# A change to a kernel

A Trainium2 kernel in raw Bass. Each change is traced through the code before it is run; then its result is given, and at the end why.

## The inputs

From the reference program:

~~~python
kernel_name = 'mk_decoder_postln_d1_seqx_r8_61fc00'
~~~

The reference program's inputs, by name, type and shape:

~~~text
x: float32 [4, 256, 256]
ctx_1024: float32 [4, 256, 128]
L0_attn_weight_qkv: float32 [3072, 256]
L0_attn_weight_proj: float32 [256, 2048]
L0_xattn_in_proj_w: float32 [256, 128]
L0_xattn_conv_w: float32 [256, 1, 4]
L0_xattn_conv_b: float32 [256]
L0_xattn_x_proj_w: float32 [40, 256]
L0_xattn_dt_proj_w: float32 [256, 8]
L0_xattn_dt_proj_b: float32 [256]
L0_xattn_A_log: float32 [256, 16]
L0_xattn_D: float32 [256]
L0_ffn_W_up: float32 [256, 256]
L0_ffn_W_down: float32 [256, 256]
L0_ffn_W_gate: float32 [8, 256]
L0_ffn_W_expert: float32 [256, 256]
~~~

## The kernel

This version passes the check below. Parts that the changes do not touch are left out, as marked.

~~~python
from contextlib import ExitStack
import concourse.bass as bass
from concourse import mybir
ALU = mybir.AluOpType
ACT = mybir.ActivationFunctionType
AX = mybir.AxisListType
F32 = mybir.dt.float32
F16 = mybir.dt.float16
BF16 = mybir.dt.bfloat16
I32 = mybir.dt.int32
P = 128
B, S, HID = 4, 256, 256
NH, NKV, D = 16, 4, 128
QPG = NH // NKV
GW = (QPG + 2) * D
NG = B * NKV
T = B * S
KT = HID // P
DM, NS, DC, DTR = 128, 16, 4, 8
DT = 256 // P
NE = 8
# ... lines 22 to 27 stand in the diff
Y_OUT = 1.0 / 256.0
MASKED = -3.0e38
SMALL = 0.01
def batch_group(i):
    return (i // NKV, i % NKV) if isinstance(i, int) else ((i >> 2) & 3, i & 3)
def decoder_kernel(nc, xT, x, wqkvT, wpT, ctxT, inT, conv_w, conv_b, xprojT, dtT, dt_b, A_log, D_skip,
                   upT, downT, gateT, expert, out):
    bc_rows = nc.dram_tensor("bc_rows", (2 * NS, T), F32, kind="Internal").ap()
    with ExitStack() as ctx:
        def sb(name, shape, dt=F32):
            return ctx.enter_context(nc.sbuf_tensor(name, shape, dt))
        def sem(name):
            return ctx.enter_context(nc.semaphore(name))
        xT_f = sb("xT_f", [P, KT, T])
        xT_hi = sb("xT_hi", [P, KT, T], F16)
# ... lines 43 to 49 left out
        resid = sb("resid", [P, B * KT, HID])
# ... lines 51 to 62 left out
        ident = sb("ident", [P, P])
# ... lines 64 to 68 left out
        cb = sb("cb", [P, DT])
        xp_w = sb("xp_w", [P, DT, DTR + 2 * NS])
        dt_w = sb("dt_w", [DTR, 2 * P])
        dtb = sb("dtb", [P, DT])
        a_mat = sb("a_mat", [P, DT, NS])
        d_col = sb("d_col", [P, DT])
        u = sb("u", [P, DT, T])
        dt = sb("dt", [P, DT, T])
        du = sb("du", [P, DT, T])
        y_acc = sb("y_acc", [P, DT, T])
        decay = sb("decay", [P, DT, T])
        drive = sb("drive", [P, DT, T])
        h_st = sb("h_st", [P, DT, B * (S + DC - 1)])
        b_row = sb("b_row", [P, T])
        c_row = sb("c_row", [P, 2, T])
# ... lines 84 to 96 stand in the diff
        top_s = sb("top_s", [P, 2 * B, 1])
        top_r = sb("top_r", [P, 2 * B, 1])
        rw = sb("rw", [P, 2 * B, 2])
        rw_sum = sb("rw_sum", [P, 2 * B, 1])
        ctx_sb = du[:, 0, :]
        x_pad = h_st[:].rearrange("p j (b l) -> p j b l", b=B)
        wq_flat = wqkv_f[:].rearrange("p k n -> p (k n)")
        z_silu = wq_flat[:, 0:2048].rearrange("p (t n) -> p t n", n=HID)
        gated = wq_flat[:, 2048:4096].rearrange("p (t n) -> p t n", n=HID)
        x2T = wq_flat[:, 4096:6144].rearrange("p (k t) -> p k t", k=KT)
        wp_flat = wp_f[:].rearrange("p h n -> p (h n)")
# ... lines 108 to 114 stand in the diff
        ps_pt = [bank[5], bank[6]]
        x_loaded, x_rest_loaded = sem("x_loaded"), sem("x_rest_loaded")
        wq0_loaded, wq1_loaded, wq_loaded = sem("wq0_loaded"), sem("wq1_loaded"), sem("wq_loaded")
        wp0_loaded, wp_loaded = sem("wp0_loaded"), sem("wp_loaded")
        ctx_loaded, cw_loaded, scanw_loaded, late_loaded = sem("ctx_loaded"), sem("cw_loaded"), sem("scanw_loaded"), sem("late_loaded")
        bc_stored, b_loaded, c_loaded, out_stored = sem("bc_stored"), sem("b_loaded"), sem("c_loaded"), sem("out_stored")
        pad_zeroed, consts, consts_b = sem("pad_zeroed"), sem("consts"), sem("consts_b")
        x_hi_done, x_lo_done, x_rest_lo = sem("x_hi_done"), sem("x_lo_done"), sem("x_rest_lo")
        wq_hi_done, wq_lo_done = sem("wq_hi_done"), sem("wq_lo_done")
        wp_hi_done, wp_lo_done = sem("wp_hi_done"), sem("wp_lo_done")
        in_done, pad_done, conv0_done, conv1_done, u_done = (sem("in_done"), sem("pad_done"), sem("conv0_done"),
                                                             sem("conv1_done"), sem("u_done"))
        xp_done, xdbl_done, dtp_done, dt_out = sem("xp_done"), sem("xdbl_done"), sem("dtp_done"), sem("dt_out")
        sp_exp, sp_ln, series0, a_exp, a_done = sem("sp_exp"), sem("sp_ln"), sem("series0"), sem("a_exp"), sem("a_done")
        series1, dt_log, dt_ready, du_done = sem("series1"), sem("dt_log"), sem("dt_ready"), sem("du_done")
        qk_ready, v_ready, qk_hi, qkv_out = sem("qk_ready"), sem("v_ready"), sem("qk_hi"), sem("qkv_out")
        scores_ready, max_done, exp_done = sem("scores_ready"), sem("max_done"), sem("exp_done")
        rsum_ready, probs_ready = sem("rsum_ready"), sem("probs_ready")
# ... lines 133 to 145 stand in the diff
            return bank[3 + unit if isinstance(i, int) and i == 0 else 3]
        block = ctx.enter_context(nc.Block())
        def loop(engine, start, end):
            return nc.Fori(start, end, engines=[engine], hint_back_edge=True)
        @block.sync
        def _(sp):
            xT_v = xT.rearrange("(k p) t -> p k t", p=P)
            wq_v = wqkvT.rearrange("(k p) n -> p k n", p=P)
            wp_v = wpT.rearrange("(h p) n -> p h n", p=P)
            sp.dma_start(ctx_sb, ctxT).then_inc(ctx_loaded, 16)
            sp.dma_start(in_w[:], inT).then_inc(ctx_loaded, 16)
            sp.dma_start(xT_f[:, :, 0:S], xT_v[:, :, 0:S]).then_inc(x_loaded, 16)
            sp.dma_start(wqkv_f[:, :, 0:GW], wq_v[:, :, 0:GW]).then_inc(wq0_loaded, 16)
            sp.dma_start(cw[:], conv_w.rearrange("(j p) k -> p j k", p=P)).then_inc(cw_loaded, 16)
            sp.dma_start(wqkv_f[:, :, GW:2 * GW], wq_v[:, :, GW:2 * GW]).then_inc(wq1_loaded, 16)
            sp.dma_start(wp_f[:, 0:QPG, :], wp_v[:, 0:QPG, :]).then_inc(wp0_loaded, 16)
            with nc.allow_non_contiguous_dma(reason="three short columns"):
                sp.dma_start(cb[:], conv_b.rearrange("(j p) -> p j", p=P)).then_inc(scanw_loaded, 16)
                sp.dma_start(dtb[:], dt_b.rearrange("(j p) -> p j", p=P)).then_inc(scanw_loaded, 16)
                sp.dma_start(d_col[:], D_skip.rearrange("(j p) -> p j", p=P)).then_inc(scanw_loaded, 16)
            sp.dma_start(xp_w[:], xprojT.rearrange("(j p) n -> p j n", p=P)).then_inc(scanw_loaded, 16)
            sp.dma_start(dt_w[:], dtT).then_inc(scanw_loaded, 16)
            sp.dma_start(a_mat[:], A_log.rearrange("(j p) n -> p j n", p=P)).then_inc(scanw_loaded, 16)
            sp.dma_start(wqkv_f[:, :, 2 * GW:], wq_v[:, :, 2 * GW:]).then_inc(wq_loaded, 16)
            sp.dma_start(wp_f[:, QPG:, :], wp_v[:, QPG:, :]).then_inc(wp_loaded, 16)
            sp.dma_start(xT_f[:, :, S:], xT_v[:, :, S:]).then_inc(x_rest_loaded, 16)
# ... lines 172 to 179 stand in the diff
            sp.dma_start(b_row[:], bc_rows[0:1, :].broadcast_to((P, T))).then_inc(b_loaded, 16)
            sp.dma_start(c_row[:, 0, :], bc_rows[NS:NS + 1, :].broadcast_to((P, T))).then_inc(c_loaded, 16)
            sp.wait_ge(c_loaded, 16)
            sp.dma_start(c_row[:, 1, :], bc_rows[NS + 1:NS + 2, :].broadcast_to((P, T))).then_inc(c_loaded, 16)
            with sp.Fori(1, NS - 2, 2) as n:
                for m in range(2):
                    sp.wait_ge(drive_ready, 2 * n + 2 * m)
                    sp.dma_start(b_row[:], bc_rows[bass.ds(n + m, 1), :].broadcast_to((P, T))).then_inc(b_loaded, 16)
                    sp.wait_ge(c_loaded, 16 * n + 16 * (m + 1))
                    sp.wait_ge(hc_ready, 2 * n + 2 * m)
                    sp.dma_start(c_row[:, m, :], bc_rows[bass.ds(n + (NS + 1 + m), 1), :].broadcast_to((P, T))
                                 ).then_inc(c_loaded, 16)
            sp.wait_ge(drive_ready, 2 * NS - 2)
            sp.dma_start(b_row[:], bc_rows[NS - 1:NS, :].broadcast_to((P, T))).then_inc(b_loaded, 16)
            out_v = out.rearrange("b (a p) n -> b p a n", p=P)
            for b in range(B):
                sp.wait_ge(y_ready, 2 * b + 2)
                sp.dma_start(out_v[b], res3[:, 2 * b:2 * b + 2, :]).then_inc(out_stored, 16)
            sp.wait_ge(out_stored, 16 * B)
        @block.tensor
        def _(pe):
            def products(o, lhs, rhs, start=True, stop=True, skip=False):
                n = len(lhs)
                for k in range(n):
                    (lh, ll), (rh, rl) = lhs[k], rhs[k]
# ... lines 205 to 208 left out
            def wq(g, off):
                return [(wqkv_hi[:, k, bass.ds(g * GW + off, D)], wqkv_lo[:, k, bass.ds(g * GW + off, D)]) for k in range(KT)]
            def xt(at, n):
                return [(xT_hi[:, k, bass.ds(at, n)], xT_lo[:, k, bass.ds(at, n)]) for k in range(KT)]
# ... lines 213 to 217 left out
            def k_unit(i):
                b, g = batch_group(i)
                products(ps_qkv(i, 2)[:, 0:S], wq(g, QPG * D), xt(b * S, S)).then_inc(qk_ready, 1)
# ... lines 221 to 296 left out
            def step(i, last=False, at=lambda place: None):
                transposes(i, 0)
                pe.wait_ge(qkv_out, 4 * i + 4)
                transposes(i, 1)
                at("q01")
                if not last:
                    q_unit(i + 1, 0)
                pv(i, 0)
                pv(i, 1)
                at("pv1")
                transposes(i, 2)
                transposes(i, 3)
                if not last:
                    pe.wait_ge(qkv_out, 4 * i + 5)
                    at("q23")
                    q_unit(i + 1, 1)
                at("pr01")
                project(i, 0)
                at("k")
                if not last:
                    pe.wait_ge(qkv_out, 4 * i + 6)
                    k_unit(i + 1)
                pv(i, 2)
                pv(i, 3)
                at("pv3")
                if not last:
                    pe.wait_ge(qkv_out, 4 * i + 7)
                    pe.wait_ge(exp_done, 4 * i + 4)
                    scores(i + 1)
                    at("v")
                    v_unit(i + 1)
                at("pr23")
                project(i, 1)
                at("end")
            def in_step0(place):
                if place == "q01":
                    pe.wait_ge(wq_lo_done, 2)
                elif place == "pr01":
                    pe.wait_ge(wp_lo_done, 1)
                elif place == "v":
                    pe.wait_ge(pt_out, QPG)
# ... lines 338 to 341 left out
                elif place == "end":
                    pe.wait_ge(xdbl_done, 2)
            def in_step1(place):
                if place == "q01":
                    pe.wait_ge(wq_lo_done, 3)
                elif place == "pr01":
                    pe.wait_ge(wp_lo_done, 2)
                elif place == "k":
# ... lines 350 to 410 stand in the diff
                act.wait_ge(in_done, 2 * j + c + 1)
                act.activation(x_pad[:, j, 2 * c:2 * c + 2, DC - 1:],
                               bank[4 + 2 * j + c][:].rearrange("p (b l) -> p b l", b=2), ACT.Copy).then_inc(pad_done, 1)
            def wq_high(g):
                w = slice(g * GW, (g + 1) * GW)
                act.activation(wqkv_hi[:, :, w], wqkv_f[:, :, w], ACT.Copy, scale=W_SCALE).then_inc(wq_hi_done, 1)
            act.wait_ge(x_loaded, 16)
            act.activation(xT_hi[:, :, 0:S], xT_f[:, :, 0:S], ACT.Copy).then_inc(x_hi_done, 1)
# ... lines 419 to 426 left out
            def qk_high(i, unit):
                act.wait_ge(qk_ready, 3 * i + unit + 1)
                o, n = ((q_hi[:, 0:512], 512), (q_hi[:, 512:1024], 512), (k_hi[:], 256))[unit]
                act.activation(o, ps_qkv(i, unit)[:, 0:n], ACT.Copy, scale=QK_OUT).then_inc(qk_hi, 1)
# ... lines 431 to 450 left out
            def scan_decay(n, j):
                act.wait_ge(scan_done, 2 * n + j + 1)
                act.activation(decay[:, j, :].rearrange("p (b l) -> p b l", b=B)[:, :, 1:],
                               dt[:, j, :].rearrange("p (b l) -> p b l", b=B)[:, :, 1:], ACT.Exp,
                               scale=a_mat[:, j, bass.ds(n, 1)]).then_inc(decay_ready, 1)
# ... lines 456 to 461 left out
            def step(i, slot, last=False):
                pt_copy(i, 0)
                pt_copy(i, 1)
                if not last:
                    qk_high(i + 1, 0)
                o_high(i, 0)
                pt_copy(i, 2)
                pt_copy(i, 3)
                if not last:
                    slot("q23")
                    qk_high(i + 1, 1)
                slot("k")
                if not last:
                    qk_high(i + 1, 2)
                slot("o")
                o_high(i, 1)
                if not last:
                    for h in range(QPG):
                        exps(i + 1, h)
                slot("end")
            def in_step0(slot):
# ... lines 483 to 487 left out
                if slot == "o":
                    act.wait_ge(conv0_done, DC)
                    act.activation(u[:, 0, :], decay[:, 0, :], ACT.Silu, bias=cb[:, 0:1]).then_inc(u_done, 1)
                    act.wait_ge(conv1_done, 2 * DC - 1)
                    act.activation(u[:, 1, :], decay[:, 1, :], ACT.Silu, bias=cb[:, 1:2]).then_inc(u_done, 1)
                if slot == "end":
                    for c in range(2):
                        act.wait_ge(xp_done, c + 1)
                        act.activation(xdbl[:, c * 512:(c + 1) * 512], bank[5 + c][0:DTR + 2 * NS, :],
                                       ACT.Copy).then_inc(xdbl_done, 1)
            def dt_copy(j, c):
                act.wait_ge(dtp_done, 2 * j + c + 1)
                w = slice(c * 512, (c + 1) * 512)
                act.activation(decay[:, j, w], bank[5 + c][:], ACT.Abs, bias=dtb[:, j:j + 1])
                act.activation(du[:, j, w], bank[5 + c][:], ACT.Relu, bias=dtb[:, j:j + 1]).then_inc(dt_out, 1)
            def soft_exp(j):
                act.wait_ge(dt_out, 2 * j + 2)
                act.activation(decay[:, j, :], decay[:, j, :], ACT.Exp, scale=-1.0).then_inc(sp_exp, 1)
            def soft_log(j):
                act.wait_ge(sp_exp, j + 1)
                act.activation(dt[:, j, :], decay[:, j, :], ACT.Ln, bias=1.0).then_inc(sp_ln, 1)
            def in_step1(slot):
                if slot == "k":
# ... lines 511 to 521 stand in the diff
                    soft_log(1)
                    act.preload_act_table(ACT.Exp)
            def in_step3(slot):
                if slot == "k":
                    act.wait_ge(a_done, 1)
# ... lines 527 to 529 left out
                scan_slots(0)(slot)
            def scan_slots(n):
                return lambda slot: scan_decay(n, "ko".index(slot)) if slot in "ko" else None
            step(0, in_step0)
            step(1, in_step1)
            step(2, in_step2)
            step(LAG, in_step3)
# ... lines 537 to 559 stand in the diff
            dve.tensor_tensor(xT_lo[:, :, 0:S], xT_f[:, :, 0:S], xT_hi[:, :, 0:S], ALU.subtract).then_inc(x_lo_done, 1)
            def wq_low(g):
                dve.wait_ge(wq_hi_done, g + 1)
                w = slice(g * GW, (g + 1) * GW)
                dve.scalar_tensor_tensor(out=wqkv_lo[:, :, w], in0=wqkv_f[:, :, w], scalar=W_SCALE, in1=wqkv_hi[:, :, w],
                                         op0=ALU.mult, op1=ALU.subtract).then_inc(wq_lo_done, 1)
            def wp_low(g):
                dve.wait_ge(wp_hi_done, g + 1)
                w = slice(g * QPG, (g + 1) * QPG)
                dve.scalar_tensor_tensor(out=wp_lo[:, w, :], in0=wp_f[:, w, :], scalar=W_SCALE, in1=wp_hi[:, w, :],
                                         op0=ALU.mult, op1=ALU.subtract).then_inc(wp_lo_done, 1)
            def conv_tap(k):
                acc = decay[:, 0, :].rearrange("p (b l) -> p b l", b=B)
                if k == 0:
# ... lines 574 to 576 left out
                    dve.tensor_scalar(acc, x_pad[:, 0, :, 0:S], cw[:, 0, 0:1], None, ALU.mult).then_inc(conv0_done, 1)
                else:
                    dve.wait_ge(conv0_done, k)
                    dve.scalar_tensor_tensor(out=acc, in0=x_pad[:, 0, :, k:k + S], scalar=cw[:, 0, k:k + 1], in1=acc,
                                             op0=ALU.mult, op1=ALU.add).then_inc(conv0_done, 1)
# ... lines 582 to 596 left out
            def normalise_probs(i, h):
                dve.wait_ge(exp_done, 4 * i + h + 1)
# ... lines 599 to 601 left out
                dve.tensor_scalar(e_sb[:, h, P:], e_sb[:, h, P:], rsum[:, h, 1:2], None, ALU.mult).then_inc(probs_ready, 1)
            def add_projection(i):
                dve.wait_ge(proj_done, 2 * i + 2)
                if not (isinstance(i, int) and i == 0):
                    dve.wait_ge(proj_added, i)
                r = resid[:, bass.ds(batch_group(i)[0] * 2, 2), :].rearrange("p a n -> p (a n)")
                dve.scalar_tensor_tensor(out=r, in0=ps_proj[:], scalar=Y_OUT, in1=r, op0=ALU.mult,
                                         op1=ALU.add).then_inc(proj_added, 1)
            def o_low(i, pair):
                dve.wait_ge(o_hi_done, 2 * i + pair + 1)
                dve.tensor_tensor(o_lo[:, 2 * pair:2 * pair + 2, :].rearrange("p h s -> p (h s)"), ps_o[:],
                                  o_hi[:, 2 * pair:2 * pair + 2, :].rearrange("p h s -> p (h s)"),
                                  ALU.subtract).then_inc(o_lo_done, 1)
            def scan(n, j):
# ... lines 616 to 622 stand in the diff
                dve.wait_ge(scan_done, 2 * n + j + 3)
                dve.wait_ge(c_loaded, 16 * n + 16)
                dve.tensor_tensor(h_st[:, j, 0:T], h_st[:, j, 0:T], c_row[:, bass.ds(n & 1, 1), :].rearrange("p a t -> p (a t)"),
                                  ALU.mult).then_inc(hc_ready, 1)
# ... lines 627 to 637 left out
            def step(i, slot, last=False):
                normalise_probs(i, 2)
                normalise_probs(i, 3)
                slot(0)
                if not last:
                    qkv_low(i + 1, 0)
                if not (isinstance(i, int) and i == 0):
                    add_projection(i - 1)
                o_low(i, 0)
                slot(1)
                if not last:
                    qkv_low(i + 1, 1)
                slot(2)
                if not last:
                    qkv_low(i + 1, 2)
                slot(3)
                o_low(i, 1)
                if not last:
                    row_max(i + 1)
                    normalise_probs(i + 1, 0)
                    v_copy(i + 1)
                    normalise_probs(i + 1, 1)
# ... lines 660 to 698 left out
            def in_step2(slot):
                if slot == 0:
                    series_of_tile0()
                if slot == 3:
                    softplus(0)
            def in_step3(slot):
                if slot == 1:
                    softplus(1)
                scan_slots(0)(slot)
            def scan_slots(n):
                def slot(s):
                    if s >= 2 or not (isinstance(n, int) and n == 0):
                        (scan, times_c)[s % 2](*((n - 1, 1) if s < 2 else (n, 0)))
                return slot
            step(0, in_step0)
            step(1, in_step1)
            step(2, in_step2)
# ... lines 716 to 764 stand in the diff
                dve.wait_ge(route_exp, b + 1)
                dve.tensor_tensor(top_s[:, two, :], top_e[:, two, 0:1], top_e[:, two, 1:2], ALU.add).then_inc(route, 1)
                dve.wait_ge(route, n + 4)
                dve.reciprocal(top_r[:, two, :], top_s[:, two, :]).then_inc(route, 1)
                dve.wait_ge(route, n + 5)
                dve.tensor_tensor(rw[:, two, :], top_e[:, two, :], top_r[:, two, :].broadcast_to((P, 2, 2)),
# ... lines 771 to 793 stand in the diff
                               channel_multiplier=1).then_inc(consts, 1)
            pool.affine_select(out=mask_f[:], in_=mask_f[:], compare_op=ALU.is_ge, fill=MASKED, base=0, pattern=[[-1, P]],
                               channel_multiplier=1).then_inc(consts, 1)
            pool.wait_ge(consts, 4)
            pool.tensor_copy(ident_b[:], ident[:]).then_inc(consts_b, 1)
            pool.tensor_copy(mask_b[:], mask_f[:]).then_inc(consts_b, 1)
            def wq_high(g):
                w = slice(g * GW, (g + 1) * GW)
                pool.tensor_scalar(wqkv_hi[:, :, w], wqkv_f[:, :, w], W_SCALE, 1.0, ALU.mult, ALU.mult).then_inc(wq_hi_done, 1)
            def wp_high(g):
                w = slice(g * QPG, (g + 1) * QPG)
                pool.tensor_scalar(wp_hi[:, w, :], wp_f[:, w, :], W_SCALE, 1.0, ALU.mult, ALU.mult).then_inc(wp_hi_done, 1)
            def conv_tap(k):
# ... lines 807 to 812 left out
                pool.tensor_scalar(acc if k == 0 else tap, x_pad[:, 1, :, k:k + S], cw[:, 1, k:k + 1], 1.0, ALU.mult,
                                   ALU.mult).then_inc(conv1_done, 1)
# ... lines 815 to 833 left out
            for j in range(DT):
                pool.wait_ge(u_done, j + 1)
                pool.tensor_scalar(y_acc[:, j, :], u[:, j, :], d_col[:, j:j + 1], 1.0, ALU.mult, ALU.mult).then_inc(acc_done, 1)
            def dt_u(j):
                pool.wait_ge(dt_ready, j + 1)
                pool.tensor_tensor(du[:, j, :], dt[:, j, :], u[:, j, :], ALU.mult).then_inc(du_done, 1)
            def drive_in(n, j):
                pool.wait_ge(b_loaded, 16 * n + 16)
                pool.wait_ge(scan_done, 2 * n + j + 1)
                pool.tensor_tensor(drive[:, j, :], du[:, j, :], b_row[:], ALU.mult).then_inc(drive_ready, 1)
            def accumulate(n, j):
                pool.wait_ge(hc_ready, 2 * n + j + 1)
                pool.wait_ge(acc_done, 2 * n + j + 1)
                pool.tensor_tensor(y_acc[:, j, :], y_acc[:, j, :], h_st[:, j, 0:T], ALU.add).then_inc(acc_done, 1)
            e, r = decay[:, 1, :], drive[:, 1, :]
            pool.wait_ge(sp_exp, 2)
            pool.tensor_scalar(r, e, 1.0 / 3.0, -0.5, ALU.mult, ALU.add).then_inc(series1, 1)
            pool.wait_ge(series1, 1)
            pool.tensor_tensor(r, r, e, ALU.mult).then_inc(series1, 1)
            pool.wait_ge(series1, 2)
            pool.tensor_scalar(r, r, 1.0, 1.0, ALU.mult, ALU.add).then_inc(series1, 1)
            pool.wait_ge(series1, 3)
            pool.tensor_tensor(r, r, e, ALU.mult).then_inc(series1, 1)
            for j in range(DT):
# ... lines 858 to 877 stand in the diff
    import numpy as np
    import concourse.bacc as bacc
    from concourse.bass_utils import run_bass_kernel_spmd
    x2 = np.asarray(x).reshape(B * S, HID)
    layout = {
        "xT": x2.T, "x": x2, "wqkvT": np.asarray(L0_attn_weight_qkv).T, "wpT": np.asarray(L0_attn_weight_proj).T,
        "ctxT": np.asarray(ctx_1024).reshape(B * S, DM).T, "inT": np.asarray(L0_xattn_in_proj_w).T,
# ... lines 885 to 887 left out
        "gateT": np.asarray(L0_ffn_W_gate).T, "expert": L0_ffn_W_expert,
# ... lines 889 to 899 left out
~~~

## The check

Each version is built for the chip and then run in the instruction-level simulator with its race detector on. The run must end, and the outputs must be finite and agree with the reference within bounds. A version can fail by a data race, a semaphore race, a deadlock, NaN or inf, wrong values, a read of memory that it has not written, or a refusal by the build. The simulator fills memory that was never written with NaN and refuses most reads of bytes that still belong to an earlier tile.

## Change 1, to the kernel above

~~~diff
--- before.py
+++ after.py
@@ -22,6 +22,8 @@
 EPS = 1e-5
 PE, ACTE, DVE, POOL = (mybir.EngineType.PE, mybir.EngineType.Activation, mybir.EngineType.DVE, mybir.EngineType.Pool)
 LAG = 3
+PE_TILE = DT * (NG - 1 - LAG) - 1
+TILES = DT * NS
 W_SCALE = 64.0
 QK_OUT = float(D) ** -0.25 / W_SCALE
 V_OUT = 1.0 / 16.0
@@ -84,13 +86,11 @@
         xdbl = sb("xdbl", [DTR + 2 * NS, T])
         up_w = sb("up_w", [P, KT, HID])
         down_w = sb("down_w", [P, KT, HID])
-        gate_w = sb("gate_w", [P, KT, NE])
-        exp_w = sb("exp_w", [P, KT, HID])
+        exp_w = sb("exp_w", [P, KT, HID + NE])
         stats = sb("stats", [P, 2 * B, 6])
         mv = sb("mv", [P, 2 * B, 2])
-        veps = sb("veps", [P, 2 * B])
         rstd = sb("rstd", [P, 2 * B])
-        mhalf = sb("mhalf", [P, 2 * B])
+        shift = sb("shift", [P, 2 * B])
         top = sb("top", [P, 2 * B, 8])
         top_d = sb("top_d", [P, 2 * B, 2])
         top_e = sb("top_e", [P, 2 * B, 2])
@@ -108,7 +108,9 @@
         hidden = wp_flat[:, 0:2048].rearrange("p (k t) -> p k t", k=KT)
         res3 = wp_flat[:, 2048:4096].rearrange("p (t n) -> p t n", n=HID)
         res2 = y_acc[:].rearrange("p j (t n) -> p (j t) n", n=HID)
-        bank = [ctx.enter_context(nc.psum_tensor(f"bank{n}", [P, 512], F32)) for n in range(8)]
+        y_ps = ctx.enter_context(nc.psum_tensor("y_ps", [P, 4, 512], F32))
+        bank = [y_ps[:, n, :] for n in range(4)]
+        bank += [ctx.enter_context(nc.psum_tensor(f"bank{n}", [P, 512], F32))[:] for n in range(4, 8)]
         ps_s0 = bank[0][:].rearrange("p (h t) -> p h t", h=QPG)
         ps_s1 = [bank[1 + n][:].rearrange("p (h t) -> p h t", h=2) for n in range(2)]
         ps_proj, ps_o = bank[4], bank[7]
@@ -133,13 +135,13 @@
         pt_ready, pt_out = sem("pt_ready"), sem("pt_out")
         pv_done, o_hi_done, o_lo_done = sem("pv_done"), sem("o_hi_done"), sem("o_lo_done")
         proj_done, proj_added = sem("proj_done"), sem("proj_added")
-        decay_ready, drive_ready, scan_done, hc_ready, acc_done = (sem("decay_ready"), sem("drive_ready"), sem("scan_done"),
-                                                                   sem("hc_ready"), sem("acc_done"))
-        st_done, mv_done, veps_done, rstd_done = sem("st_done"), sem("mv_done"), sem("veps_done"), sem("rstd_done")
+        decay_ready, drive_ready, scan_done, hc_ready, acc_done, ysum_done = (
+            sem("decay_ready"), sem("drive_ready"), sem("scan_done"), sem("hc_ready"), sem("acc_done"), sem("ysum_done"))
+        st_done, mv_done, rstd_done, shift_done = sem("st_done"), sem("mv_done"), sem("rstd_done"), sem("shift_done")
         x1_ready, z_ready, gated_ready, gT_ready, res2_ready = (sem("x1_ready"), sem("z_ready"), sem("gated_ready"),
                                                                 sem("gT_ready"), sem("res2_ready"))
         x2_ready, x2T_ps, x2T_ready = sem("x2_ready"), sem("x2T_ps"), sem("x2T_ready")
-        up_done, relu_done, gates_done, moe_done = sem("up_done"), sem("relu_done"), sem("gates_done"), sem("moe_done")
+        up_done, relu_done, expert_done, down_done = sem("up_done"), sem("relu_done"), sem("expert_done"), sem("down_done")
         route, route_exp, mix_done, res3_ready, y_ready = (sem("route"), sem("route_exp"), sem("mix_done"),
                                                            sem("res3_ready"), sem("y_ready"))
         def ps_qkv(i, unit):
@@ -172,8 +174,8 @@
             sp.dma_start(resid[:], x.rearrange("(t p) n -> p t n", p=P)).then_inc(late_loaded, 16)
             sp.dma_start(up_w[:], upT.rearrange("(k p) n -> p k n", p=P)).then_inc(late_loaded, 16)
             sp.dma_start(down_w[:], downT.rearrange("(k p) n -> p k n", p=P)).then_inc(late_loaded, 16)
-            sp.dma_start(gate_w[:], gateT.rearrange("(k p) n -> p k n", p=P)).then_inc(late_loaded, 16)
-            sp.dma_start(exp_w[:], expert.rearrange("(k p) n -> p k n", p=P)).then_inc(late_loaded, 16)
+            sp.dma_start(exp_w[:, :, HID:], gateT.rearrange("(k p) n -> p k n", p=P)).then_inc(late_loaded, 16)
+            sp.dma_start(exp_w[:, :, 0:HID], expert.rearrange("(k p) n -> p k n", p=P)).then_inc(late_loaded, 16)
             sp.wait_ge(xdbl_done, 2)
             sp.dma_start(bc_rows, xdbl[DTR:, :]).then_inc(bc_stored, 16)
             sp.wait_ge(bc_stored, 16)
@@ -350,61 +352,95 @@
                     pe.wait_ge(pt_out, 2 * QPG)
                     dt_proj(0, 0)
                     dt_proj(0, 1)
-                elif place == "v":
-                    pe.wait_ge(dt_out, 1)
+                elif place == "end":
+                    pe.wait_ge(dt_out, 2)
+                    pe.wait_ge(wq_lo_done, NKV)
+                    pe.wait_ge(wp_lo_done, NKV)
+                    pe.wait_ge(x_rest_lo, 2)
+            def in_step2(place):
+                if place == "k":
+                    pe.wait_ge(pt_out, 3 * QPG)
                     dt_proj(1, 0)
-                    pe.wait_ge(dt_out, 2)
                     dt_proj(1, 1)
                 elif place == "end":
                     pe.wait_ge(dt_out, 4)
-                    pe.wait_ge(wq_lo_done, NKV)
-                    pe.wait_ge(wp_lo_done, NKV)
-                    pe.wait_ge(x_rest_lo, 2)
+            def in_last_step(place):
+                if place == "k":
+                    add_tile(PE_TILE)
+                elif place == "pr23":
+                    add_tile(PE_TILE + 1)
             step(0, at=in_step0)
             step(1, at=in_step1)
-            with loop(PE, 2, NG - 1) as i:
+            step(2, at=in_step2)
+            with loop(PE, 3, NG - 1) as i:
                 step(i)
-            step(NG - 1, last=True)
+            def add_tile(m):
+                j = m % DT
+                if m < PE_TILE + DT:
+                    pe.wait_ge(exp_done, 4 * NG)
+                    pe.wait_ge(qkv_out, 4 * NG)
+                pe.wait_ge(hc_ready, m + 1)
+                for c in range(2):
+                    a = pe.matmul(y_ps[:, 2 * j + c, :], ident[:], h_st[:, j, c * 512:(c + 1) * 512],
+                                  start=m < PE_TILE + DT, stop=m >= TILES - DT)
+                a.then_inc(ysum_done, 1)
+            step(NG - 1, last=True, at=in_last_step)
+            pe.wait_ge(acc_done, DT + PE_TILE)
+            for j in range(DT):
+                for c in range(2):
+                    pe.matmul(y_ps[:, 2 * j + c, :], ident[:], y_acc[:, j, c * 512:(c + 1) * 512], start=False, stop=False)
+            for m in range(PE_TILE + 2, TILES):
+                add_tile(m)
             pe.wait_ge(late_loaded, 16 * 5)
+            pe.wait_ge(proj_added, NG)
             for b in range(B):
                 pe.wait_ge(gated_ready, b + 1)
                 for a in range(2):
                     for j in range(2):
-                        m = pe.transpose(bank[b][:, a * HID + j * P:a * HID + (j + 1) * P],
+                        m = pe.transpose(bank[4 + b][:, a * HID + j * P:a * HID + (j + 1) * P],
                                          gated[:, 2 * b + j, a * P:(a + 1) * P], ident[:])
                 m.then_inc(gT_ready, 1)
-            pe.wait_ge(proj_added, NG)
-            for b in range(B):
+            def x2_transposes(b):
                 pe.wait_ge(x2_ready, 2 * b + 2)
                 for k in range(KT):
                     for a in range(2):
-                        m = pe.transpose(bank[4 + b][:, k * S + a * P:k * S + (a + 1) * P],
+                        m = pe.transpose(bank[b][:, k * S + a * P:k * S + (a + 1) * P],
                                          res2[:, 2 * b + a, k * P:(k + 1) * P], ident[:])
                 m.then_inc(x2T_ps, 1)
-            for b in range(B):
+            def up(b):
                 pe.wait_ge(x2T_ready, b + 1)
                 for o in range(2):
                     for k in range(KT):
-                        m = pe.matmul(bank[b][:, o * S:(o + 1) * S], up_w[:, k, o * P:(o + 1) * P],
+                        m = pe.matmul(bank[4 + b][:, o * S:(o + 1) * S], up_w[:, k, o * P:(o + 1) * P],
                                       x2T[:, k, b * S:(b + 1) * S], start=k == 0, stop=k == KT - 1)
                 m.then_inc(up_done, 1)
-                for t in range(2 * b, 2 * b + 2):
+            def expert_and_down(b):
+                for t in (2 * b, 2 * b + 1):
+                    if t < 4:
+                        pe.wait_ge(x2T_ready, t + 1)
+                    else:
+                        pe.wait_ge(mix_done, 4 * ((t - 4) // 2) + t % 2 + 1)
                     for k in range(KT):
-                        m = pe.matmul(bank[4][:, t * NE:(t + 1) * NE], x2T[:, k, t * P:(t + 1) * P], gate_w[:, k, :],
+                        m = pe.matmul(bank[t % 4][:, 0:HID + NE], x2T[:, k, t * P:(t + 1) * P], exp_w[:, k, :],
                                       start=k == 0, stop=k == KT - 1)
-                m.then_inc(gates_done, 1)
-            for t in range(2 * B):
-                o = bank[(5, 6, 7, 0, 1, 2)[t % 6]]
-                pe.wait_ge(relu_done, t // 2 + 1 if t < 6 else B)
-                if t == 3:
-                    pe.wait_ge(relu_done, 3)
-                if t >= 6:
-                    pe.wait_ge(mix_done, 2 * (t - 5))
-                for k in range(KT):
-                    pe.matmul(o[:, 0:HID], hidden[:, k, t * P:(t + 1) * P], down_w[:, k, :], start=k == 0, stop=k == KT - 1)
-                for k in range(KT):
-                    m = pe.matmul(o[:, HID:], x2T[:, k, t * P:(t + 1) * P], exp_w[:, k, :], start=k == 0, stop=k == KT - 1)
-                m.then_inc(moe_done, 1)
+                    m.then_inc(expert_done, 1)
+                pe.wait_ge(relu_done, b + 1)
+                for t in (2 * b, 2 * b + 1):
+                    for k in range(KT):
+                        m = pe.matmul(bank[4 + b][:, (t % 2) * HID:(t % 2 + 1) * HID], hidden[:, k, t * P:(t + 1) * P],
+                                      down_w[:, k, :], start=k == 0, stop=k == KT - 1)
+                m.then_inc(down_done, 1)
+            x2_transposes(0)
+            x2_transposes(1)
+            up(0)
+            x2_transposes(2)
+            up(1)
+            x2_transposes(3)
+            up(2)
+            expert_and_down(0)
+            up(3)
+            for b in range(1, B):
+                expert_and_down(b)
         @block.scalar
         def _(act):
             def pad(j, c):
@@ -511,11 +547,10 @@
                     dt_copy(0, 0)
                     dt_copy(0, 1)
                     soft_exp(0)
-                if slot == "end":
+            def in_step2(slot):
+                if slot == "k":
                     dt_copy(1, 0)
                     dt_copy(1, 1)
-            def in_step2(slot):
-                if slot == "q23":
                     soft_exp(1)
                 if slot == "o":
                     soft_log(0)
@@ -537,23 +572,52 @@
             with loop(ACTE, LAG + 1, NG - 1) as i:
                 step(i, scan_slots(i - LAG))
             step(NG - 1, scan_slots(NG - 1 - LAG), last=True)
-            for n in range(NS - LAG, NS):
+            def x1(b):
+                act.wait_ge(shift_done, b + 1)
+                for t in (2 * b, 2 * b + 1):
+                    act.activation(resid[:, t, :], resid[:, t, :], ACT.Identity, bias=shift[:, t:t + 1],
+                                   scale=rstd[:, t:t + 1]).then_inc(x1_ready, 1)
+            for n in range(NG - LAG, NS):
                 for j in range(DT):
                     scan_decay(n, j)
+                if n == NG - LAG:
+                    x1(0)
+                    x1(1)
+                elif n == NS - 2:
+                    x1(2)
+                    x1(3)
             for b in range(B):
                 act.wait_ge(x1_ready, 2 * b + 2)
                 act.activation(z_silu[:, 2 * b:2 * b + 2, :], resid[:, 2 * b:2 * b + 2, :], ACT.Silu).then_inc(z_ready, 1)
-            for b in range(B):
+            act.preload_act_table(ACT.Exp)
+            def x2T_copy(b):
                 act.wait_ge(x2T_ps, b + 1)
-                act.activation(x2T[:, :, b * S:(b + 1) * S], bank[4 + b][:].rearrange("p (k s) -> p k s", k=KT),
+                act.activation(x2T[:, :, b * S:(b + 1) * S], bank[b].rearrange("p (k s) -> p k s", k=KT),
                                ACT.Copy).then_inc(x2T_ready, 1)
-            for b in range(B):
+            def relu(b):
                 act.wait_ge(up_done, b + 1)
-                act.activation(hidden[:, :, b * S:(b + 1) * S], bank[b][:].rearrange("p (k s) -> p k s", k=KT),
+                act.activation(hidden[:, :, b * S:(b + 1) * S], bank[4 + b].rearrange("p (k s) -> p k s", k=KT),
                                ACT.Relu).then_inc(relu_done, 1)
-            for b in range(B):
+            def route_exps(b):
                 act.wait_ge(route, 7 * b + 3)
                 act.activation(top_e[:, 2 * b:2 * b + 2, :], top_d[:, 2 * b:2 * b + 2, :], ACT.Exp).then_inc(route_exp, 1)
+            def last_norm(b):
+                act.wait_ge(shift_done, B + b + 1)
+                for t in (2 * b, 2 * b + 1):
+                    act.activation(res3[:, t, :], res3[:, t, :], ACT.Identity, bias=shift[:, t:t + 1],
+                                   scale=rstd[:, t:t + 1]).then_inc(y_ready, 1)
+            x2T_copy(0)
+            x2T_copy(1)
+            relu(0)
+            x2T_copy(2)
+            relu(1)
+            x2T_copy(3)
+            relu(2)
+            route_exps(0)
+            relu(3)
+            for b in range(1, B):
+                route_exps(b)
+                last_norm(b - 1)
         @block.vector
         def _(dve):
             dve.wait_ge(x_hi_done, 1)
@@ -616,7 +680,10 @@
                 m = 2 * n + j
                 dve.wait_ge(decay_ready, m + 1)
                 dve.wait_ge(drive_ready, m + 1)
-                dve.wait_ge(acc_done, m + 1)
+                if isinstance(m, int) and m >= PE_TILE + DT:
+                    dve.wait_ge(ysum_done, m - DT - PE_TILE + 1)
+                else:
+                    dve.wait_ge(acc_done, m + 1)
                 dve.tensor_tensor_scan(h_st[:, j, 0:T], decay[:, j, :], drive[:, j, :], 0.0, ALU.mult,
                                        ALU.add).then_inc(scan_done, 1)
             def times_c(n, j):
@@ -716,49 +783,58 @@
             step(LAG, in_step3)
             with loop(DVE, LAG + 1, NG - 1) as i:
                 step(i, scan_slots(i - LAG))
-            step(NG - 1, scan_slots(NG - 1 - LAG), last=True)
-            add_projection(NG - 1)
-            dve.wait_ge(proj_added, NG)
-            for n in range(NS - LAG, NS):
-                for s in range(4):
-                    scan_slots(n)(s)
-            scan(NS - 1, 1)
-            times_c(NS - 1, 1)
-            def moments(buf, nth, ready=None, per=1):
-                for t in range(2 * B):
-                    if ready is not None:
-                        dve.wait_ge(ready, (t // per) + 1)
+            def batch_moments(buf, nth, b, with_shift):
+                n, two = B * nth + b, slice(2 * b, 2 * b + 2)
+                for t in (2 * b, 2 * b + 1):
                     dve.bn_stats(stats[:, t, :], buf[:, t, :]).then_inc(st_done, 1)
-                    if t % 2:
-                        dve.wait_ge(st_done, 8 * nth + t + 1)
-                        for s in (t - 1, t):
-                            dve.bn_aggr(mv[:, s, :], stats[:, s, :]).then_inc(mv_done, 1)
-            def normalise(buf, nth, done):
-                for t in range(2 * B):
-                    dve.wait_ge(rstd_done, 4 * nth + t // 2 + 1)
+                dve.wait_ge(st_done, 2 * n + 2)
+                for t in (2 * b, 2 * b + 1):
+                    dve.bn_aggr(mv[:, t, :], stats[:, t, :]).then_inc(mv_done, 1)
+                dve.wait_ge(mv_done, 2 * n + 2)
+                dve.tensor_scalar(rstd[:, two], mv[:, two, 1], EPS, -0.5, ALU.add, ALU.mult).then_inc(rstd_done, 1)
+                dve.wait_ge(rstd_done, n + 1)
+                if with_shift:
+                    dve.scalar_tensor_tensor(out=shift[:, two], in0=mv[:, two, 0], scalar=-1.0, in1=rstd[:, two],
+                                             op0=ALU.mult, op1=ALU.mult).then_inc(shift_done, 1)
+            def normalise(buf, b, done):
+                for t in (2 * b, 2 * b + 1):
                     dve.tensor_scalar(buf[:, t, :], buf[:, t, :], mv[:, t, 0:1], rstd[:, t:t + 1], ALU.subtract,
                                       ALU.mult).then_inc(done, 1)
-            moments(resid, 0)
-            normalise(resid, 0, x1_ready)
-            dve.wait_ge(acc_done, 2 * NS + 2)
+            def in_last_step(slot):
+                scan_slots(NG - 1 - LAG)(slot)
+                if slot == 2:
+                    batch_moments(resid, 0, 0, True)
+                    batch_moments(resid, 0, 1, True)
+            step(NG - 1, in_last_step, last=True)
+            batch_moments(resid, 0, 2, True)
+            for m in range(PE_TILE + 2, TILES):
+                n, j = divmod(m, DT)
+                scan(n, j)
+                times_c(n, j)
+                if m == PE_TILE + 3:
+                    add_projection(NG - 1)
+                    dve.wait_ge(proj_added, NG)
+                    batch_moments(resid, 0, 3, True)
+            dve.wait_ge(ysum_done, TILES - PE_TILE)
+            gate_in = y_ps[:].rearrange("p (j c) (b l) -> p (c b) j l", j=DT, b=2)
             for b in range(B):
                 dve.wait_ge(z_ready, b + 1)
-                dve.tensor_tensor(gated[:, 2 * b:2 * b + 2, :], y_acc[:, :, b * S:(b + 1) * S], z_silu[:, 2 * b:2 * b + 2, :],
+                dve.tensor_tensor(gated[:, 2 * b:2 * b + 2, :], gate_in[:, b, :, :], z_silu[:, 2 * b:2 * b + 2, :],
                                   ALU.mult).then_inc(gated_ready, 1)
-            dve.wait_ge(gated_ready, B)
             dve.wait_ge(x1_ready, 2 * B)
             for b in range(B):
+                two = slice(2 * b, 2 * b + 2)
                 dve.wait_ge(gT_ready, b + 1)
-                dve.tensor_tensor(res2[:, 2 * b:2 * b + 2, :], bank[b][:].rearrange("p (a n) -> p a n", a=2),
-                                  resid[:, 2 * b:2 * b + 2, :], ALU.add).then_inc(res2_ready, 1)
-            moments(res2, 1, res2_ready, 2)
-            normalise(res2, 1, x2_ready)
+                dve.tensor_tensor(res2[:, two, :], bank[4 + b].rearrange("p (a n) -> p a n", a=2),
+                                  resid[:, two, :], ALU.add).then_inc(res2_ready, 1)
+                dve.wait_ge(res2_ready, b + 1)
+                batch_moments(res2, 1, b, False)
+                normalise(res2, b, x2_ready)
             for b in range(B):
-                n = 7 * b
-                two = slice(2 * b, 2 * b + 2)
-                dve.wait_ge(gates_done, B)
+                n, two = 7 * b, slice(2 * b, 2 * b + 2)
                 for t in (2 * b, 2 * b + 1):
-                    dve.max(top[:, t, :], bank[4][:, t * NE:(t + 1) * NE]).then_inc(route, 1)
+                    dve.wait_ge(expert_done, t + 1)
+                    dve.max(top[:, t, :], bank[t % 4][:, HID:HID + NE]).then_inc(route, 1)
                 dve.wait_ge(route, n + 2)
                 dve.tensor_tensor(top_d[:, two, :], top[:, two, 0:2], top[:, two, 0:1].broadcast_to((P, 2, 2)),
                                   ALU.subtract).then_inc(route, 1)
@@ -771,23 +847,24 @@
                                   ALU.mult).then_inc(route, 1)
                 dve.wait_ge(route, n + 6)
                 dve.tensor_tensor(rw_sum[:, two, :], rw[:, two, 0:1], rw[:, two, 1:2], ALU.add).then_inc(route, 1)
-            dve.wait_ge(x2_ready, 2 * B)
-            for t in range(2 * B):
-                o = bank[(5, 6, 7, 0, 1, 2)[t % 6]]
-                dve.wait_ge(moe_done, t + 1)
-                dve.wait_ge(route, 7 * (t // 2) + 7)
-                dve.scalar_tensor_tensor(out=res3[:, t, :], in0=o[:, HID:], scalar=rw_sum[:, t, :], in1=res2[:, t, :],
-                                         op0=ALU.mult, op1=ALU.add).then_inc(mix_done, 1)
-                dve.wait_ge(mix_done, 2 * t + 1)
-                dve.tensor_tensor(res3[:, t, :], o[:, 0:HID], res3[:, t, :], ALU.add).then_inc(mix_done, 1)
-            dve.wait_ge(mix_done, 4 * B)
-            moments(res3, 2)
-            normalise(res3, 2, y_ready)
+                dve.wait_ge(route, n + 7)
+                dve.wait_ge(x2_ready, 2 * b + 2)
+                for t in (2 * b, 2 * b + 1):
+                    dve.scalar_tensor_tensor(out=res3[:, t, :], in0=bank[t % 4][:, 0:HID], scalar=rw_sum[:, t, :],
+                                             in1=res2[:, t, :], op0=ALU.mult, op1=ALU.add).then_inc(mix_done, 1)
+                dve.wait_ge(down_done, b + 1)
+                dve.wait_ge(mix_done, 4 * b + 2)
+                for t in (2 * b, 2 * b + 1):
+                    dve.tensor_tensor(res3[:, t, :], bank[4 + b][:, (t % 2) * HID:(t % 2 + 1) * HID], res3[:, t, :],
+                                      ALU.add).then_inc(mix_done, 1)
+                dve.wait_ge(mix_done, 4 * b + 4)
+                batch_moments(res3, 2, b, b < B - 1)
+                if b == B - 1:
+                    normalise(res3, b, y_ready)
         @block.gpsimd
         def _(pool):
             pool.memset(x_pad[:, :, :, 0:DC - 1], 0.0).then_inc(pad_zeroed, 1)
             pool.memset(mask_f[:], 0.0).then_inc(consts, 1)
-            pool.memset(mhalf[:], -0.5)
             pool.memset(ident[:], 0.0).then_inc(consts, 1)
             pool.wait_ge(consts, 2)
             pool.affine_select(out=ident[:], in_=ident[:], compare_op=ALU.not_equal, fill=1.0, base=0, pattern=[[-1, P]],
@@ -858,20 +935,15 @@
                 dt_u(j)
                 pool.wait_ge(du_done, j + 1)
                 drive_in(0, j)
-            with loop(POOL, 0, NS - 1) as n:
+            last = PE_TILE // DT
+            with loop(POOL, 0, last) as n:
                 for j in range(DT):
                     accumulate(n, j)
                     drive_in(n + 1, j)
-            for j in range(DT):
-                accumulate(NS - 1, j)
-            for nth in range(3):
-                for b in range(B):
-                    n = 4 * nth + b
-                    two = slice(2 * b, 2 * b + 2)
-                    pool.wait_ge(mv_done, 2 * n + 2)
-                    pool.tensor_scalar(veps[:, two], mv[:, two, 1], EPS, None, ALU.add).then_inc(veps_done, 1)
-                    pool.wait_ge(veps_done, n + 1)
-                    pool.tensor_tensor(rstd[:, two], veps[:, two], mhalf[:, two], ALU.pow).then_inc(rstd_done, 1)
+            accumulate(last, 0)
+            for n in range(last, NS - 1):
+                for j in range(DT):
+                    drive_in(n + 1, j)
 def kernel(x, ctx_1024, L0_attn_weight_qkv, L0_attn_weight_proj, L0_xattn_in_proj_w, L0_xattn_conv_w, L0_xattn_conv_b,
            L0_xattn_x_proj_w, L0_xattn_dt_proj_w, L0_xattn_dt_proj_b, L0_xattn_A_log, L0_xattn_D, L0_ffn_W_up, L0_ffn_W_down,
            L0_ffn_W_gate, L0_ffn_W_expert):
~~~

### Trace

1. Hunks in order.
- Constants PE_TILE = 2·(16−1−3)−1 = 23 and TILES = 32.
- `gate_w` merges into `exp_w` [P, KT, 264]; `veps` and `mhalf` go; `shift` comes.
- Banks 0-3 become `y_ps`.
- Semaphores `ysum_done`, `shift_done`, `expert_done`, `down_done` replace four others.
- SP loads gate and expert weights into slices of `exp_w`.
- PE moves dt_proj(1,·) to step 2, sums scan tiles 23-31 into `y_ps`, and reorders the FFN.
- ACT moves dt_copy(1,·), takes x1, and interleaves copies, relu, route exps and `last_norm`.
- DVE gets the new scan wait, `batch_moments`, gating from PSUM and per-batch routing and mixing.
- Pool stops accumulating after tile 22 and drops the rstd work.

2. Does the Pool/PE split of the scan sum lose a tile? Pool's loop is n = 0..10, tiles 0-21, then `accumulate(last, 0)` adds tile 22. `acc_done` reaches 2 + 23 = 25. PE waits for `DT + PE_TILE` = 25 before adding `y_acc`. PE adds tiles 23 and 24 in the last step and 25-31 after it. Every tile from 0 to 31 is summed once.

3. Are the accumulation flags right? Tile 23 has j = 1 and starts banks 2 and 3; tile 24 has j = 0 and starts banks 0 and 1. Later matmuls use start False, and 30 and 31 stop. Each `first_mm` owns its whole bank, so no open group is cleared, consistent with the zero region that the Trainium skill's PSUM page describes. The earlier contents of banks 0-3 are guarded by `exp_done >= 4 * NG` and `qkv_out >= 4 * NG`.

4. Can a scan overwrite `h_st` too soon? Tile 24 waits `acc_done >= 25`, so tile 22 has been consumed. Tile 25 waits `ysum_done >= 25-2-23+1` = 1, so tile 23 has been added by PE. Tile 31 waits 7, tile 29's add. The count matches a distance of two.

5. Do the last-step waits form a cycle? PE's add_tile(23) at "k" needs hc_ready 24, which DVE gives at slot 1 after o_low(15,0). Add_tile(24) at "pr23" needs hc_ready 25 from slot 3, before o_low(15,1). Neither DVE slot needs project(15,1). Pool gives drive_in(11,1) inside the loop and drive_in(12,0) after accumulate(11,0), whose hc_ready 23 does not depend on it. ACT's x1(3) needs shift_done 4, made by DVE after tile 26; tiles 25 to 27 have their decays issued before x1(2). The chain moves.

6. What does `batch_moments` compute? It replaces
`pool.tensor_scalar(veps[:, two], mv[:, two, 1], EPS, None, ALU.add)` and
`pool.tensor_tensor(rstd[:, two], veps[:, two], mhalf[:, two], ALU.pow)`, where mhalf was −0.5. The old rstd is (var + EPS)^−0.5. The new line is
`dve.tensor_scalar(rstd[:, two], mv[:, two, 1], EPS, -0.5, ALU.add, ALU.mult)`. That gives −0.5·(var + EPS). With var = 1 the old value is about 1.0 and the new about −0.5; with var = 4 it is 0.5 against −2. No later line raises it to a power.

7. Does the use of rstd cancel this? `shift` = −mean·rstd, and ACT's Identity gives x·rstd + shift = (x − mean)·rstd, linear in rstd. `normalise` also multiplies by it directly. The final norm applies it to res3, stored by SP as the output. A layer norm with rstd negative flips the sign and leaves the scale proportional to variance. Even with three uses, the last norm alone gives output of standard deviation 0.5·var^1.5 where 1 is expected. The values stay finite: exps take top_d ≤ 0 from sorted maxima, and the sums in the reciprocal are at least 1. This is certain on every schedule.

8. Is the reuse of stats, rstd and shift ordered? For nth 1, DVE has waited `x1_ready >= 2 * B`, so ACT has read rstd and shift. For nth 2, `x2_ready >= 2 * b + 2` covers the normalise reads. shift_done counts 4 then 5, 6, 7, matching `B + b + 1`.
resid for batches 0-2 is complete, since add_projection(14) waits proj_added 14; batch 3 follows `proj_added, NG`.

9. The PSUM handoffs in the FFN: x2_transposes into banks 0-3 come after all four gated_ready waits, so DVE's reads of `y_ps` are over. up(b) writes bank 4+b after x2T_ready, which follows the res2 read. Expert tiles 0-3 wait x2T_ready t+1. Tiles 4, 5, 6, 7 wait mix_done 1, 2, 5, 6, exactly after the stt that frees each bank. Down waits relu_done. The width 264 fits one bank. `route` has seven increments per batch, matching `7 * b`.

10. Can y_ready be met by the wrong increments? ACT gives six through last_norm(0..2) and DVE gives two in `normalise(res3, b, y_ready)` for b = 3. ACT issues last_norm(2) after route_exps(3), and DVE's batch 3 waits only for that exp, not for last_norm(2). So SP's `wait_ge(y_ready, 6)` could in principle be met by 4 + 2. In time, batch 3 on DVE still has the sums, mixing, statistics and normalise to go, while last_norm(2) has its shift ready, so the bad order is improbable, but no line closes it. A detector that counts possible increments could name it.

11. Weighing. The certain fault is the multiply in place of the power, which spoils all three norms in every run with finite numbers. The y_ready sharing is a possible semaphore race that depends on how strictly the detector treats two incrementing engines. The forecast is a run that ends with finite but wrong outputs, with the semaphore race as the second possibility.

Verdict before the run: it gives wrong values (chance of passing: 2 in 100).

### Result

The version produced NaN or inf.

~~~text
NonfiniteError: dt.float32@wp_f_set+3328:[[4096, 128], [1, 256]]_scaled_and_biased has 107 nonfinite elements, 0.3265380859375%
~~~

## Trying a fix

Step 6 found it. `wp_f_set+3328` is 2048 + 5·256: `res3[:, 5, :]` in `last_norm(2)`. The 107 nonfinite elements, 0.3265 percent of 128·256, fit overflow from three variance-scaled norms, against step 7's finite forecast. Step 10's `y_ready` gap is closed too.

~~~diff
--- before.py
+++ after.py
@@ -792,5 +792,5 @@
                     dve.bn_aggr(mv[:, t, :], stats[:, t, :]).then_inc(mv_done, 1)
                 dve.wait_ge(mv_done, 2 * n + 2)
-                dve.tensor_scalar(rstd[:, two], mv[:, two, 1], EPS, -0.5, ALU.add, ALU.mult).then_inc(rstd_done, 1)
+                dve.tensor_scalar(rstd[:, two], mv[:, two, 1], EPS, -0.5, ALU.add, ALU.pow).then_inc(rstd_done, 1)
                 dve.wait_ge(rstd_done, n + 1)
                 if with_shift:
@@ -861,4 +861,5 @@
                 batch_moments(res3, 2, b, b < B - 1)
                 if b == B - 1:
+                    dve.wait_ge(y_ready, 2 * (B - 1))
                     normalise(res3, b, y_ready)
         @block.gpsimd
~~~

`ALU.pow` restores (var + EPS)^-0.5 for all three norms, so their outputs return to unit scale. The added wait puts DVE's last two `y_ready` increments after ACT's six, which the wait for 6 counts; `last_norm(2)` needs batch 2's shift and, ahead of it on ACT, `route_exps(3)`, whose `route` count DVE gives before the added wait, so no cycle arises. The risks are the build refusing `pow` as the second DVE operation and a later fault that the early stop hid; both look small. Chance of passing: 88 in 100.

The patched version was refused by the build.

~~~text
DOES NOT COMPILE: (TensorScalarPtr: I-2081)Source Kernel "kernel:"File "kernel.py",line 794 [INTERNAL_ERROR] [NCC_IXCG864] ISA check failed
 6# 0x0000565027E9E59B in bin/walrus_driver
[cut]
~~~

### A second try, on top of the first

The run shows that the first try's cause stands but its patch fell short. The build's ISA check NCC_IXCG864 refused a `TensorScalarPtr` at line 794; the rest of the message is cut. Counted from the hunk header, line 794 is DVE's `rstd` line in `batch_moments`, the line given `ALU.pow`. The kernel before the change built with Pool's `tensor_tensor` power against `mhalf`, so DVE should add EPS and Pool should take the power in place. The placement is decisive: batches 0 to 2 block DVE before tile 25's scan, while `drive_in` for tile 27 needs that scan. Batch 3 blocks it after tile 26. Hence three powers follow the drive for tile 25, the fourth follows tile 27, and the rest follow the drives.

~~~diff
--- before.py
+++ after.py
@@ -92,4 +92,5 @@
         rstd = sb("rstd", [P, 2 * B])
         shift = sb("shift", [P, 2 * B])
+        mhalf = sb("mhalf", [P, 2 * B])
         top = sb("top", [P, 2 * B, 8])
         top_d = sb("top_d", [P, 2 * B, 2])
@@ -792,6 +793,6 @@
                     dve.bn_aggr(mv[:, t, :], stats[:, t, :]).then_inc(mv_done, 1)
                 dve.wait_ge(mv_done, 2 * n + 2)
-                dve.tensor_scalar(rstd[:, two], mv[:, two, 1], EPS, -0.5, ALU.add, ALU.pow).then_inc(rstd_done, 1)
-                dve.wait_ge(rstd_done, n + 1)
+                dve.tensor_scalar(rstd[:, two], mv[:, two, 1], EPS, None, ALU.add).then_inc(rstd_done, 1)
+                dve.wait_ge(rstd_done, 2 * n + 2)
                 if with_shift:
                     dve.scalar_tensor_tensor(out=shift[:, two], in0=mv[:, two, 0], scalar=-1.0, in1=rstd[:, two],
@@ -867,4 +868,5 @@
             pool.memset(x_pad[:, :, :, 0:DC - 1], 0.0).then_inc(pad_zeroed, 1)
             pool.memset(mask_f[:], 0.0).then_inc(consts, 1)
+            pool.memset(mhalf[:], -0.5)
             pool.memset(ident[:], 0.0).then_inc(consts, 1)
             pool.wait_ge(consts, 2)
@@ -943,7 +945,18 @@
                     drive_in(n + 1, j)
             accumulate(last, 0)
+            def power(n):
+                two = slice(2 * (n % B), 2 * (n % B) + 2)
+                pool.wait_ge(rstd_done, 2 * n + 1)
+                pool.tensor_tensor(rstd[:, two], rstd[:, two], mhalf[:, two], ALU.pow).then_inc(rstd_done, 1)
             for n in range(last, NS - 1):
                 for j in range(DT):
                     drive_in(n + 1, j)
+                if n == last:
+                    for b in range(B - 1):
+                        power(b)
+                elif n == last + 1:
+                    power(B - 1)
+            for n in range(B, 3 * B):
+                power(n)
 def kernel(x, ctx_1024, L0_attn_weight_qkv, L0_attn_weight_proj, L0_xattn_in_proj_w, L0_xattn_conv_w, L0_xattn_conv_b,
            L0_xattn_x_proj_w, L0_xattn_dt_proj_w, L0_xattn_dt_proj_b, L0_xattn_A_log, L0_xattn_D, L0_ffn_W_up, L0_ffn_W_down,
~~~

The power returns in the form that built before. `rstd_done` now alternates: DVE's add makes it 2n + 1, Pool's power 2n + 2, and each engine waits for the other, so no count is shared loosely. `mhalf` takes less space than the removed tiles. The main risk is a deadlock from Pool's order; tiles 24 to 27 are driven before DVE needs them. A fault hidden so far remains possible. Chance of passing: 87 in 100.

The patched version passed the check.

The pass confirms that restoring the power cures the fault; it was not run on a chip. The refusal by the build did not itself show that the first try's cause stands, since that version never ran; the pass does. The overflow path stays inferred, since the input scale is not printed. The build refused only the fused add and power on DVE. The change's move of the `rstd` work off Pool is partly given up, and DVE now waits for Pool inside `batch_moments`. The added `y_ready` wait was not tested alone.

## Why change 1 failed

Multiplying by −0.5 is not raising to −0.5. That is arithmetic in the code, and before the change Pool's `ALU.pow` with `mhalf` supplied it. The wrong norm returns about 0.5·σ³, so fp32 (limit about 3.4e38) overflows once σ is near 9e12. A NaN in `rstd` or `shift` would spoil whole rows of 256. A chip would compute the same wrong norm; ScalarE computes in fp32 by the Trainium skill's ScalarE page.

The trace in hindsight. Step 7 says "The values stay finite: exps take top_d ≤ 0 from sorted maxima, and the sums in the reciprocal are at least 1". Only the exponentials and the reciprocal were examined, and the cubing was applied to "the last norm alone".

The printed chain shows x1 feeding `z_silu` and res2, x2 feeding the expert and down products, and res3 being normed again. Three cubings compound, so a σ of a few tens at the first norm can reach the fp32 limit at the third. Without the input scale, finiteness could not be asserted, and the choice between wrong values and NaN or inf should have stayed open. Step 11 repeats the claim with "in every run with finite numbers". Step 1 also miscounts: the four new semaphores replace three, `veps_done`, `gates_done` and `moe_done`; this has no bearing on the fault.

Step 10's second fault did not appear in the first run, which stopped in `last_norm(2)`. It is a race by the rule for waits: DVE's last two `y_ready` increments are ordered neither after SP's wait for 6 nor after the six from ACT that it counts. Whether the detector would report it was not run. The patched version closes it with `dve.wait_ge(y_ready, 2 * (B - 1))`.

To carry over. When a change makes a normalisation scale wrong, follow the wrong scale through every later norm and compare the compounded size with the fp32 limit before choosing between wrong values and NaN or inf.
